# A change to a kernel

A Trainium2 kernel in raw Bass. Each change is traced through the code before it is run; then its result is given, and at the end why.

## The inputs

From the reference program:

~~~python
kernel_name = 'mk_macaron_d1_jaxref_r8_fdc018'
_drawn_inputs = setup_inputs
def setup_inputs(seed: int=0):
    np.random.seed(seed)
    _w = jnp.asarray
    def _L0_attn_setup():
        import jax, jax.numpy as jnp
        import numpy as np
        D_MODEL = 256
        N_HEADS = 16
        HEAD_DIM = D_MODEL // N_HEADS
        key = jax.random.key(seed)
        ks = jax.random.split(key, 5)
        b, l, d = (2, 256, D_MODEL)
        x = jax.random.normal(ks[0], (b, l, d), dtype=jnp.float32)
        s_qkv = 1.0 / np.sqrt(d)
        W_qkv = jax.random.uniform(ks[1], (3 * d, d), dtype=jnp.float32, minval=-s_qkv, maxval=s_qkv)
        b_qkv = jax.random.uniform(ks[2], (3 * d,), dtype=jnp.float32, minval=-s_qkv, maxval=s_qkv)
        W_out = jax.random.uniform(ks[3], (d, d), dtype=jnp.float32, minval=-s_qkv, maxval=s_qkv)
        b_out = jax.random.uniform(ks[4], (d,), dtype=jnp.float32, minval=-s_qkv, maxval=s_qkv)
        return {'x': x, 'W_qkv': W_qkv, 'b_qkv': b_qkv, 'W_out': W_out, 'b_out': b_out}
    _L0_attn_in = _L0_attn_setup()
    def _L0_ffn_setup():
        import jax, jax.numpy as jnp
        import numpy as np
        HIDDEN = 256
        N_EXPERTS = 8
        N_SHARED = 2
        TOP_K = 2
        MOE_FF = 176
        SHARED_FF = N_SHARED * MOE_FF
        SCALE = 2.5
        BATCH, SEQ = (2, 128)
        key = jax.random.key(seed)
        ks = jax.random.split(key, 8)
        s = 0.02
        return {'hidden_states': jax.random.normal(ks[0], (BATCH, SEQ, HIDDEN), jnp.float32), 'gate_w': jax.random.normal(ks[1], (N_EXPERTS, HIDDEN), jnp.float32) * s, 'shared_wg': jax.random.normal(ks[2], (SHARED_FF, HIDDEN), jnp.float32) * s, 'shared_wu': jax.random.normal(ks[3], (SHARED_FF, HIDDEN), jnp.float32) * s, 'shared_wd': jax.random.normal(ks[4], (HIDDEN, SHARED_FF), jnp.float32) * s, 'exp_wg': jax.random.normal(ks[5], (N_EXPERTS, MOE_FF, HIDDEN), jnp.float32) * s, 'exp_wu': jax.random.normal(ks[6], (N_EXPERTS, MOE_FF, HIDDEN), jnp.float32) * s, 'exp_wd': jax.random.normal(ks[7], (N_EXPERTS, HIDDEN, MOE_FF), jnp.float32) * s}
    _L0_ffn_in = _L0_ffn_setup()
    _d = {'L0_attn_x': _L0_attn_in['x'], 'L0_attn_W_qkv': _L0_attn_in['W_qkv'], 'L0_attn_b_qkv': _L0_attn_in['b_qkv'], 'L0_attn_W_out': _L0_attn_in['W_out'], 'L0_attn_b_out': _L0_attn_in['b_out'], 'L0_ffn_gate_w': _L0_ffn_in['gate_w'], 'L0_ffn_shared_wg': _L0_ffn_in['shared_wg'], 'L0_ffn_shared_wu': _L0_ffn_in['shared_wu'], 'L0_ffn_shared_wd': _L0_ffn_in['shared_wd'], 'L0_ffn_exp_wg': _L0_ffn_in['exp_wg'], 'L0_ffn_exp_wu': _L0_ffn_in['exp_wu'], 'L0_ffn_exp_wd': _L0_ffn_in['exp_wd']}
    _x0 = _d['L0_attn_x']
    _d['L0_attn_x'] = jax.random.normal(jax.random.fold_in(jax.random.key(seed), 1), (4, 1024, 256), dtype=_x0.dtype)
    del _x0
    return _d
def setup_inputs(seed=0):
    import zlib
    import numpy as np
    out = dict(_drawn_inputs(seed))
    spreads = {}
    factors = {'L0_ffn_shared_wg': 2.873,
     'L0_ffn_shared_wu': 2.839,
     'L0_ffn_shared_wd': 2.84,
     'L0_ffn_gate_w': 3.099,
     'L0_ffn_exp_wg': 2.689}
    for name, (base, spread) in spreads.items():
        noise = np.random.default_rng([zlib.crc32(name.encode()), seed]).standard_normal(out[name].shape)
        drawn = base * np.exp(spread * noise) if base else spread * noise
        out[name] = jnp.asarray(drawn.astype(out[name].dtype))
    for name, factor in factors.items():
        out[name] = (out[name] * factor).astype(out[name].dtype)
    return out
~~~

## The kernel

This version passes the check below. Parts that the changes do not touch are left out, as marked.

~~~python
from contextlib import ExitStack
import concourse.bass as bass
from concourse import mybir
ALU = mybir.AluOpType
ACT = mybir.ActivationFunctionType
AX = mybir.AxisListType
F32 = mybir.dt.float32
F32R = mybir.dt.float32r
BF16 = mybir.dt.bfloat16
I32 = mybir.dt.int32
U32 = mybir.dt.uint32
ds = bass.ds
P = 128
TOP_K = 2
PARTS = 3
# ... lines 16 to 18 left out
def steps(eng, total, unroll):
    for n in range(unroll):
        yield n, n
    with eng.Fori(1, total // unroll - 1) as i:
# ... lines 23 to 26 left out
def since(n, k):
    return not isinstance(n, int) or n >= k
# ... lines 29 to 37 left out
    def sem(name):
        made.append(nc.alloc_semaphore(f"{tag}_{name}"))
        return made[-1]
    stack.callback(clear)
    return sem
class Shapes:
    def __init__(self, x, w_up, w_down, gate):
        self.B, self.L, self.D = x.shape
        self.T = self.B * self.L
# ... lines 47 to 54 left out
        self.HD = 16
        self.HEADS = self.D // self.HD
        self.G = self.HEADS // 4
        assert self.NS == 2 and self.NC == 2 and 2 * self.FH == self.FF and P // 2 < self.FH <= P and self.NT % 4 == 0 and self.NJ % 4 == 0
def feed_forward(nc, tag, S, X, ST, MV, ident, w_up, w_down, w_shared, gate, xn_dram, y_dram, out_dram):
    D, NT, NU, NS, FF, E, NJ, FH = S.D, S.NT, S.NU, S.NS, S.FF, S.E, S.NJ, S.FH
    NG = NT * TOP_K
    with ExitStack() as ctx:
        def sb(name, shape, dt=F32):
            return ctx.enter_context(nc.sbuf_tensor(f"{tag}_{name}", shape, dt))
# ... lines 65 to 75 left out
        X2 = X[:, :, :].rearrange("p t d -> p (t d)")
        MV2 = MV[:, :, :].rearrange("p t s -> p (t s)")
        NW = NT // 4
        assert NW <= NU <= NW + 2
        with ExitStack() as c1:
            sem = semaphores(nc, c1, f"{tag}1")
            def sb1(name, shape, dt=F32):
                return c1.enter_context(nc.sbuf_tensor(f"{tag}1_{name}", shape, dt))
            def ps1(name, shape):
                return c1.enter_context(nc.psum_tensor(f"{tag}1_{name}", shape, F32))
# ... lines 86 to 100 left out
            SC = sb1("SC", [P, NT, E])
# ... lines 102 to 136 left out
            CH = NG // 8
# ... lines 138 to 181 left out
            block = c1.enter_context(nc.Block())
            @block.sync
            def _(sp):
                sp.dma_start(GW[:, :, :], gate.rearrange("(c p) e -> p c e", p=P)).then_inc(gate_in, 16)
                def load_unit(u):
                    b = u % 2
                    if u >= 2:
                        sp.wait_ge(split_w, u - 1)
                    sp.dma_start(stage[:, b, :].rearrange("p (c f) -> p c f", c=2),
                                 w_up[:, u, :].rearrange("(c p) f -> p c f", p=P)).then_inc(raw_in[b], 16)
                    for at, rows, dst in down_parts(u):
                        src = w_shared[at:at + rows, :] if u < NS else w_down[u - NS, at:at + rows, :]
                        sp.dma_start(stageD[0:rows, b, dst, :], src).then_inc(raw_in[b], 16)
# ... lines 195 to 198 left out
                for k in range(2):
                    sp.wait_ge(xn_out[k], 16 * (NW // 2))
# ... lines 201 to 289 left out
            def _(dve):
# ... lines 291 to 298 left out
                nc.vector.tensor_tensor(ADD[:, :], ident[0:2 * E, 0:E], ident[0:2 * E, E:2 * E], ALU.add)
# ... lines 300 to 302 left out
                for t in range(NT):
                    last = nc.vector.bn_aggr(MV[:, t, :], ST[:, t, :])
                link(last)
                nc.vector.tensor_scalar(RSTD[:, :], MV[:, :, 1], EPS, None, ALU.add).then_inc(rstd_in, 1)
# ... lines 307 to 337 left out
                src = SC
                wide = [P, NT, E]
                for k in range(TOP_K):
                    link(nc.vector.tensor_reduce(M12[:, k, :], src[:, :, :], AX.X, ALU.max))
                    link(nc.vector.tensor_tensor(EQ[:, :, :], src[:, :, :],
# ... lines 343 to 345 left out
                    link(nc.vector.tensor_reduce(PMAX[:, :], PR[:, :, :], AX.X, ALU.max))
                    link(nc.vector.tensor_tensor(OH[:, k, :, :], PR[:, :, :],
                                                 PMAX[:, :].unsqueeze(2).to_broadcast(wide), ALU.is_equal))
                    if k == 0:
                        link(nc.vector.scalar_tensor_tensor(SC2[:, :, :], OH[:, 0, :, :], -4.0, SC[:, :, :],
                                                            ALU.mult, ALU.add))
                        src = SC2
# ... lines 353 to 378 left out
                for k in range(TOP_K):
                    link(nc.vector.tensor_tensor(EQ[:, :, :], OH[:, k, :, :],
                                                 SLOT[:, :, :].rearrange("p e t -> p t e"), ALU.mult))
                    link(nc.vector.tensor_reduce(SL[:, k, :], EQ[:, :, :], AX.X, ALU.add))
# ... lines 383 to 393 left out
                link(nc.vector.tensor_reduce(UF[:, :], GE[:, :, :], AX.X, ALU.add))
                link(nc.vector.tensor_scalar(unit_i[:, :], UF[:, :], float(E - 1), float(NS), ALU.min, ALU.add))
                for n in range(8):
                    if n >= 2:
                        dve.wait_ge(tok_done, n - 1)
                    part = slice(n * CH, (n + 1) * CH)
                    nc.vector.tensor_tensor(EQT[:, n % 2, :, :],
                                            row_f[:, 0:NJ].unsqueeze(1).to_broadcast([P, CH, NJ]),
                                            TF[:, part].unsqueeze(2).to_broadcast([P, CH, NJ]),
                                            ALU.is_equal).then_inc(onehot, 1)
                    nc.vector.tensor_tensor(RSEL[:, n % 2, :, :],
                                            row_f[:, :].unsqueeze(1).to_broadcast([P, CH, P]),
                                            RF[:, part].unsqueeze(2).to_broadcast([P, CH, P]),
# ... lines 407 to 412 left out
            def _(pe):
                def transpose_x(w, k, i):
# ... lines 415 to 417 left out
                    for c in range(2):
                        last = nc.tensor.transpose(ps_x[i][:, c * P:(c + 1) * P], XN[:, k, i, c * P:(c + 1) * P],
                                                   ident[:, :])
# ... lines 421 to 459 left out
        expert_stage(nc, tag, S, ident, WUh, WUl, WDh, WDl, tok_u, unit_i, xn_dram, y_dram)
        shared_stage(nc, tag, S, X, ST, MV, RSTD, W12, slots_u, ident, WUh, WUl, WSh, WSl, y_dram, out_dram)
def split_passes(n_chunks):
    return [(c, a, b) for c in range(n_chunks) for a, b in ((0, 0), (0, 1), (1, 0))]
def expert_stage(nc, tag, S, ident, WUh, WUl, WDh, WDl, tok_u, unit_i, xn_dram, y_dram):
    D, FF, NU, NS, NJ, FH = S.D, S.FF, S.NU, S.NS, S.NJ, S.FH
    with ExitStack() as c2:
        def sb(name, shape, dt=F32):
            return c2.enter_context(nc.sbuf_tensor(f"{tag}2_{name}", shape, dt))
        def ps(name):
            return [c2.enter_context(nc.psum_tensor(f"{tag}2_{name}{i}", [P, 512], F32)) for i in range(2)]
        sem = semaphores(nc, c2, f"{tag}2")
# ... lines 472 to 491 left out
        block = c2.enter_context(nc.Block())
# ... lines 493 to 502 left out
        def _(sp):
            for j, k in steps(sp, NJ, 4):
                sp.wait_ge(y_copied, j + 1)
                sp.dma_start(y_dram[ds(j * P, P), :], YS[:, k, :]).then_inc(y_out[k], 16)
            for k in range(4):
                sp.wait_ge(y_out[k], 16 * (NJ // 4))
        @block.scalar
        def _(act):
            def y_copy(j, k):
                act.wait_ge(y_done, j + 1)
                if since(j, 4):
                    act.wait_ge(y_out[k], 16 * quarter(j, k))
# ... lines 515 to 563 left out
        def _(pe):
# ... lines 565 to 575 left out
            def transpose_x(j, k):
                pe.wait_ge(gathered[k % 4], 16 * (quarter(j, k % 4) + 1))
                for c in range(2):
                    last = nc.tensor.transpose(ps_x[k % 2][:, c * P:(c + 1) * P], XG[:, k % 4, c * P:(c + 1) * P],
                                               ident[:, :])
# ... lines 581 to 590 left out
            def transpose_h(j, k):
                pe.wait_ge(h_ready, j + 1)
                for c in range(2):
                    last = nc.tensor.transpose(ps_h[k % 2][0:FH, c * P:(c + 1) * P], H[:, k % 2, c * FH:(c + 1) * FH],
                                               ident[:, :])
# ... lines 596 to 622 left out
def quarter(n, k):
    return n // 4 if isinstance(n, int) else (n - k) // 4
def shared_stage(nc, tag, S, X, ST, MV, RSTD, W12, slots_u, ident, WUh, WUl, WSh, WSl, y_dram, out_dram):
    D, FF, NT, NS = S.D, S.FF, S.NT, S.NS
    HC = 3
    HF = NS * FF
    with ExitStack() as c3:
        def sb(name, shape, dt=F32):
            return c3.enter_context(nc.sbuf_tensor(f"{tag}3_{name}", shape, dt))
        def ps(name):
            return [c3.enter_context(nc.psum_tensor(f"{tag}3_{name}{i}", [P, 512], F32)) for i in range(2)]
        sem = semaphores(nc, c3, f"{tag}3")
# ... lines 635 to 640 left out
        ST2 = ST[:, :, :].rearrange("p t s -> p (t s)")
        ps_x, ps_u, ps_h, ps_y = ps("ps_x"), ps("ps_u"), ps("ps_h"), ps("ps_y")
        X2 = X[:, :, :].rearrange("p t d -> p (t d)")
        MV2 = MV[:, :, :].rearrange("p t s -> p (t s)")
# ... lines 645 to 663 left out
        block = c3.enter_context(nc.Block())
# ... lines 665 to 675 left out
        def _(sp):
            if out_dram is not None:
                for t, k in steps(sp, NT, 4):
                    sp.wait_ge(x_done, t + 1)
                    sp.dma_start(out_dram[ds(t * P, P), :], X2[:, ds(t * D, D)]).then_inc(stored, 16)
                sp.wait_ge(stored, 16 * NT)
# ... lines 682 to 706 left out
        def _(dve):
# ... lines 708 to 721 left out
            def add_expert(t, k, c):
                x_t = X2[:, ds(t * D, D)]
                if c == 0:
                    dve.wait_ge(gathered[k], 32 * (quarter(t, k) + 1))
# ... lines 726 to 773 left out
        def _(pe):
            W_up, W_down = (WUh, WUl), (WSh, WSl)
            def transpose_x(t, k):
# ... lines 777 to 779 left out
                for c in range(2):
                    last = nc.tensor.transpose(ps_x[k % 2][:, c * P:(c + 1) * P],
                                               XN[:, k, c * P:(c + 1) * P], ident[:, :])
# ... lines 783 to 793 left out
            def transpose_h(t, k):
                pe.wait_ge(h_ready, 2 * t + 2)
                for c in range(HC):
                    last = nc.tensor.transpose(ps_h[k % 2][:, c * P:(c + 1) * P], H[:, k % 2, c * P:(c + 1) * P],
                                               ident[:, :])
# ... lines 799 to 803 left out
                plan = split_passes(HC)
                for i, (c, a, b) in enumerate(plan):
                    rows = min(P, HF - c * P)
                    last = nc.tensor.matmul(ps_y[k % 2][:, 0:D], hs[a][0:rows, k % 2, c * P:(c + 1) * P],
                                            W_down[b][0:rows, c, :], start=i == 0, stop=i == len(plan) - 1)
                last.then_inc(y_done, 1)
            transpose_x(0, 0)
            pe.wait_ge(zeroed, 1)
            for t, k in steps(pe, NT, 4):
                up(t, k, 0)
                if until(t, 1, NT):
                    transpose_x(t + 1, (k + 1) % 4)
                if since(t, 1):
                    transpose_h(t - 1, (k - 1) % 4)
                up(t, k, 1)
                if since(t, 2):
                    down(t - 2, (k - 2) % 4)
            transpose_h(NT - 1, 3)
            down(NT - 2, 2)
            down(NT - 1, 3)
def attention(nc, S, X, ST, MV, ident, w_qkv, b_qk, b_v, w_out, b_out):
    with ExitStack() as ctx:
# ... lines 826 to 835 stand in the diff
    assert G == 4
    NW = S.T // W
    with ExitStack() as c:
        def sb(name, shape, dt=F32):
            return c.enter_context(nc.sbuf_tensor(f"p_{name}", shape, dt))
        def ps(name, n=2):
            return [c.enter_context(nc.psum_tensor(f"p_{name}{i}", [P, 512], F32)) for i in range(n)]
        sem = semaphores(nc, c, "p")
        WR = sb("WR", [P, 2, 3 * D])
        Wh = sb("Wh", [P, 2, 3 * D], F32R)
        Wl = sb("Wl", [P, 2, 3 * D], F32R)
        BQK = sb("BQK", [P, G])
        BV = sb("BV", [P, D])
        RSTD = sb("RSTD", [P, NT])
        XN = sb("XN", [P, 4, D])
        xs = [sb("xh", [P, 2, 2, W], F32R), sb("xl", [P, 2, 2, W], F32R)]
        QK = sb("QK", [P, G, PARTS, W], BF16)
        REST = sb("REST", [P, 2, W])
        ps_x, ps_qk, ps_v = ps("ps_x"), ps("ps_qk"), ps("ps_v")
        X2 = X[:, :, :].rearrange("p t d -> p (t d)")
        MV2 = MV[:, :, :].rearrange("p t s -> p (t s)")
        V2 = V[:, :, :, :].rearrange("p t h e -> p (t h e)")
        weights_in = sem("weights_in")
        weights_hi = sem("weights_hi")
        weights = sem("weights")
        ones = sem("ones")
        chain = sem("chain")
        rstd_in = sem("rstd_in")
        rstd_out = sem("rstd_out")
        xn_ready = sem("xn_ready")
        xT_done = sem("xT_done")
        xh_done = sem("xh_done")
        xl_done = sem("xl_done")
        qk_done = sem("qk_done")
        part1_done = sem("part1_done")
        rest_done = sem("rest_done")
# ... lines 872 to 877 stand in the diff
        block = c.enter_context(nc.Block())
        @block.sync
        def _(sp):
            sp.dma_start(WR[:, :, :], w_qkv.rearrange("(c p) f -> p c f", p=P)).then_inc(weights_in, 16)
            sp.dma_start(BQK[:, :], b_qk).then_inc(weights_in, 16)
# ... lines 883 to 890 stand in the diff
                             QK[:, g, :, :]).then_inc(qk_out[g], 16)
# ... lines 892 to 903 stand in the diff
                                        ALU.subtract).then_inc(part3_done, 1)
        @block.scalar
        def _(act):
            act.wait_ge(rstd_in, 1)
            nc.scalar.activation(RSTD[:, :], RSTD[:, :], ACT.Sqrt).then_inc(rstd_out, 1)
            act.wait_ge(weights_in, 48)
            for c in (1, 0):
                nc.scalar.activation(Wh[:, c, :], WR[:, c, :], ACT.Copy).then_inc(weights_hi, 1)
            def x_high(w, k, i):
                act.wait_ge(xT_done, 4 * w + i + 1)
                if i == 0 and since(w, 2):
                    act.wait_ge(v_done, 4 * w - 4)
                nc.scalar.activation(xs[0][:, k, :, i * P:(i + 1) * P],
                                     ps_x[i % 2][:, 0:D].rearrange("p (c n) -> p c n", c=2),
                                     ACT.Copy).then_inc(xh_done, 1)
            def part_2(n, g):
                act.wait_ge(rest_done, n + 1)
                nc.scalar.activation(QK[:, g, 1, :], REST[:, g % 2, :], ACT.Copy).then_inc(part2_done, 1)
            for i in range(4):
                x_high(0, 0, i)
            for w, k in steps(act, NW, 2):
                for g in range(G):
                    if until(w, 1, NW):
                        x_high(w + 1, 1 - k, g)
                    act.wait_ge(qk_done, G * w + g + 1)
                    if since(w, 1):
                        act.wait_ge(qk_out[g], 16 * w)
                    nc.scalar.activation(QK[:, g, 0, :], ps_qk[g % 2][:, :], ACT.Identity,
                                         bias=BQK[:, g:g + 1]).then_inc(part1_done, 1)
                    if g >= 1 or since(w, 1):
                        part_2(G * w + g - 1, (g - 1) % G)
            part_2(G * NW - 1, G - 1)
        @block.vector
        def _(dve):
# ... lines 938 to 942 left out
            for t in range(NT):
                last = nc.vector.bn_aggr(MV[:, t, :], ST[:, t, :])
            link(last)
            nc.vector.tensor_scalar(RSTD[:, :], MV[:, :, 1], EPS, None, ALU.add).then_inc(rstd_in, 1)
# ... lines 947 to 949 left out
            dve.wait_ge(ones, 1)
# ... lines 951 to 965 left out
            nc.vector.tensor_tensor(Wl[:, 0, :], WR[:, 0, :], Wh[:, 0, :].bitcast(F32),
                                    ALU.subtract).then_inc(weights, 1)
# ... lines 968 to 970 left out
            for w, k in steps(dve, NW, 2):
                for g in range(G):
                    if g + 1 < G and until(w, 1, NW):
                        normalise(w + 1, g + 1)
                    if g + 1 == G and until(w, 2, NW):
# ... lines 976 to 978 left out
                    dve.wait_ge(part1_done, G * w + g + 1)
                    if g >= 2 or since(w, 1):
                        dve.wait_ge(part3_done, G * w + g - 1)
# ... lines 982 to 985 left out
                    nc.vector.tensor_tensor(
                        V2[:, ds(t * (HEADS * (HD + 1)), HEADS * (HD + 1))]
                        .rearrange("p (h e) -> p h e", h=HEADS)[:, :, 0:HD],
                        ps_v[g % 2][:, 0:D].rearrange("p (h e) -> p h e", h=HEADS),
                        BV[:, :].rearrange("p (h e) -> p h e", h=HEADS), ALU.add).then_inc(v_copied, 1)
        @block.tensor
        def _(pe):
            Ws = (Wh, Wl)
            def transpose_x(w, i):
                pe.wait_ge(xn_ready, 4 * w + i + 1)
                if i >= 2 or since(w, 1):
                    pe.wait_ge(xl_done, 4 * w + i - 1)
                for c in range(2):
                    last = nc.tensor.transpose(ps_x[i % 2][:, c * P:(c + 1) * P],
                                               XN[:, i, c * P:(c + 1) * P], ident[:, :])
                last.then_inc(xT_done, 1)
            for i in range(4):
                transpose_x(0, i)
            pe.wait_ge(weights, 2)
            for w, k in steps(pe, NW, 2):
                pe.wait_ge(xl_done, 4 * w + 4)
                for g in range(G):
                    if until(w, 1, NW):
                        transpose_x(w + 1, g)
                    if g >= 2 or since(w, 1):
                        pe.wait_ge(rest_done, G * w + g - 1)
                    for i, (c, a, b) in enumerate(split_passes(2)):
                        wt = Ws[a][:, c, 2 * g * GF:2 * (g + 1) * GF]
                        last = nc.tensor.matmul(ps_qk[g % 2][:, :], wt, xs[b][:, k, c, :], start=i == 0, stop=i == 5)
                    last.then_inc(qk_done, 1)
                    if g >= 2 or since(w, 1):
                        pe.wait_ge(v_copied, 4 * w + g - 1)
                    for i, (c, a, b) in enumerate(split_passes(2)):
# ... lines 1019 to 1025 stand in the diff
    W = 512
# ... lines 1027 to 1033 stand in the diff
    SCALE = float(HD) ** -0.5
    NEG = -1e30
    B_STEPS = [(hf, i) for hf in range(2) for i in range(4 * hf + 4)]
    NB = len(B_STEPS)
    DIAGONAL = [n for n, (hf, i) in enumerate(B_STEPS) if i >= 4 * hf]
    A_UNITS = []
    for i in range(NQ):
        for s in range(1 + i // 4):
            keys = min((i + 1) * P - s * W, W)
            wide = W // keys
            A_UNITS += [(i, s, h, min(wide, GH - h), keys) for h in range(0, GH, wide)]
    NA = len(A_UNITS)
    A_AFTER = ((0, 2, 0, 1), (1, 2, 0, 1), (2, 0, 0, 1), (0, 1, 1, 0), (1, 1, 0, 1), (1, 0, 1, 3),
               (1, 2, 1, 0), (0, 0, 4, 0), (0, 0, 1, 0), (1, 2, 0, 0), (0, 0, 2, 2), (0, 0, 2, 0))
    V_AFTER = ((0, 0, 0, 1), (1, 0, 0, 0), (1, 0, 0, 1), (0, 0, 0, 0), (0, 1, 0, 0), (0, 0, 1, 0),
               (0, 1, 0, 0), (1, 0, 0, 1), (0, 0, 0, 1), (0, 0, 0, 1), (0, 0, 0, 0), (0, 1, 0, 0))
    V_LATE = 2
    OUT_0, OUT_1, MAX_AT = (8, 0), (4, 3), (8, 0)
    COPY_0, COPY_1 = (5, 2), (1, 1)
    MAX_N = MAX_AT[0]
    UNITS = [(n, h) for n in range(NB) for h in range(GH)]
    AHEAD = NA - 27
    a_order = [(1, v) for v in range(AHEAD, NA)] + [(2, v) for v in range(AHEAD)]
    v_order = [(1, n) for n in range(NB - V_LATE, NB)] + [(0, n) for n in range(NB - V_LATE)]
    A_AT, V_AT, USES = {}, {}, []
# ... lines 1059 to 1066 left out
    def slot_use(g, k, what, ahead, index=0):
        at = USES.index((what, ahead, index))
        if not isinstance(g, int):
            return FIRST - 1 + NU * g + at, (FIRST - 1 + NU * k + at) % SLOTS_A
        q = FIRST + sum(0 <= n + use[1] < NG for n in range(g + 1) for use in USES[:at if n == g else NU])
        return q, q % SLOTS_A
    def a_slot(g, k, v):
        if isinstance(g, int) and g * NA + v < NA + AHEAD:
            q = v + g * (NA + 1)
            return q, q % SLOTS_A
        ahead = 1 if v >= AHEAD else 2
        return slot_use(g - ahead, (k - ahead) % 4, "a", ahead, v)
    def max_slot(g, k):
        if isinstance(g, int) and g == 0:
            return NA, NA % SLOTS_A
        return slot_use(g - 1, (k - 1) % 4, "max", 1)
    def out_slot(g, k, hf):
        return slot_use(g + hf, (k + hf) % 4, "out", -hf, hf)
    RING = 3
    SLOTS = 6
    LOAD = 2 * len(PAIRS) * 16
    PLACE = PARTS * 16
    assert GH == 4 and D // G == 64 and GH * NB % RING == 0 and NB * 2 % SLOTS == 0 and NB == 2 * len(PAIRS)
    assert not a_order and not v_order and NU == NA + 3 and sum(map(sum, A_AFTER)) == NA
    with ExitStack() as c:
        def sb(name, shape, dt=F32):
            return c.enter_context(nc.sbuf_tensor(f"s_{name}", shape, dt))
        def ps(name, shape):
            return c.enter_context(nc.psum_tensor(f"s_{name}", shape, F32))
# ... lines 1096 to 1103 stand in the diff
        NM = sb("NM", [P, GH * NQ])
        NMT = sb("NMT", [GH * NQ, P])
        NMR = sb("NMR", [GH * NQ, P])
        NMS = sb("NMS", [GH * NQ, PARTS, P], BF16)
        OS = sb("OS", [P, W])
        RC = sb("RC", [P, 2, 4, GH])
        identb = sb("identb", [P, P], BF16)
        zero_b = sb("zero_b", [P, GH, P], BF16)
        neg = sb("neg", [P, GH, P], BF16)
        ps_a = [ps(f"ps_a{i}", [P, W]) for i in range(SLOTS_A)]
        ps_b = [ps(f"ps_b{i}", [P, W]) for i in range(RING)]
        ps_o = ps("ps_o", [P, W])
        ATT2 = ATT[:, :, :].rearrange("p t d -> p (t d)")
# ... lines 1117 to 1123 stand in the diff
        slot_read = sem("slot_read")
        max_ready = sem("max_ready")
        maxT_done = sem("maxT_done")
        max1_done = sem("max1_done")
        rest_done = sem("rest_done")
        max2_done = sem("max2_done")
        max3_done = sem("max3_done")
        max_rows = ring("max_rows", 4)
        b_done = sem("b_done")
        exp_done = sem("exp_done")
        masked = sem("masked")
        pv_done = sem("pv_done")
        o_copied = sem("o_copied")
        oT_done = sem("oT_done")
        recip = sem("recip")
        block = c.enter_context(nc.Block())
        def turn(g, k, back):
# ... lines 1141 to 1168 stand in the diff
        def _(pool):
            nc.gpsimd.memset(zero_b[:, :, :], 0.0).then_inc(consts, 1)
            pool.wait_ge(consts, 1)
            nc.gpsimd.affine_select(out=neg[:, :, :], in_=zero_b[:, :, :], compare_op=ALU.is_ge, fill=NEG, base=0,
                                    pattern=[[0, GH], [-1, P]], channel_multiplier=1).then_inc(consts, 1)
            nc.gpsimd.tensor_copy(identb[:, :], ident[:, :]).then_inc(consts, 1)
            def split_max(g):
                pool.wait_ge(slot_read, max_slot(g, g % 4)[0] + 1)
                if g >= 1:
                    pool.wait_ge(max_rows[(g - 1) % 4], PLACE * ((g - 1) // 4 + 1))
                nc.gpsimd.tensor_copy(NMS[:, 0, :], NMT[:, :]).then_inc(max1_done, 1)
                pool.wait_ge(max1_done, g + 1)
                nc.gpsimd.tensor_tensor(NMR[:, :], NMT[:, :], NMS[:, 0, :], ALU.subtract).then_inc(rest_done, 1)
                pool.wait_ge(rest_done, g + 1)
                nc.gpsimd.tensor_copy(NMS[:, 1, :], NMR[:, :]).then_inc(max2_done, 1)
                pool.wait_ge(max2_done, g + 1)
                nc.gpsimd.tensor_tensor(NMS[:, 2, :], NMR[:, :], NMS[:, 1, :], ALU.subtract).then_inc(max3_done, 1)
            def prepare(g):
                if g >= 4:
                    pool.wait_ge(pv_done, NB * (g - 3))
                batch = V2[:, ds(g // G * NQ, NQ), g % G * GH * V1:(g % G + 1) * GH * V1]
                nc.gpsimd.tensor_copy(VG[g % 4][:, :, :], batch).then_inc(values, 1)
# ... lines 1191 to 1193 left out
            for g in range(NG):
                k = g % 4
                for n in range(NB):
                    if n in DIAGONAL:
                        for pair in range(2):
                            u = 2 * n + pair
                            pool.wait_ge(exp_done, GH * NB * g + 2 * u + 2)
# ... lines 1201 to 1209 left out
        def _(act):
            def copy_output(g, hf):
                act.wait_ge(pv_done, NB * g + (4 if hf == 0 else NB))
                if hf == 1 or since(g, 1):
                    act.wait_ge(oT_done, 2 * g + hf)
                nc.scalar.activation(OS[:, :], ps_o[:, :], ACT.Copy).then_inc(o_copied, 1)
            for g, k in steps(act, NG, 4):
                for n, h in UNITS:
                    hf, i = B_STEPS[n]
                    lo = max(0, i * P - hf * W)
                    u = GH * n + h
                    act.wait_ge(b_done, GH * NB * g + u + 1)
                    if h == 0 and (n >= SLOTS // 2 or since(g, 1)):
                        act.wait_ge(pv_done, NB * g + n + 1 - SLOTS // 2)
                    nc.scalar.activation(PR[:, u // 2 % SLOTS, u % 2, 0:W - lo], ps_b[u % RING][:, lo:W], ACT.Exp,
                                         scale=SCALE).then_inc(exp_done, 1)
                    if (n, h) == COPY_0:
                        copy_output(g, 0)
                    if (n, h) == COPY_1 and since(g, 1):
                        copy_output(g - 1, 1)
            copy_output(NG - 1, 1)
        @block.vector
# ... lines 1232 to 1239 stand in the diff
                if v == 0 and since(g, 1):
                    dve.wait_ge(max_ready, g)
                dve.wait_ge(a_done, NA * g + v + 1)
                _, slot = a_slot(g, k, v)
                nc.vector.tensor_reduce(MX[:, h:h + heads, i, s],
                                        ps_a[slot][:, 0:heads * keys].rearrange("p (h n) -> p h n", h=heads),
                                        AX.X, ALU.max).then_inc(slot_read, 1)
            def combine(g, k):
                dve.wait_ge(slot_read, a_slot(g, k, NA - 1)[0] + 1)
                if since(g, 1):
                    dve.wait_ge(maxT_done, g)
                nc.vector.tensor_reduce(NM[:, :].rearrange("p (h i) -> p h i", h=GH), MX[:, :, :, :], AX.X,
                                        ALU.max, negate=True).then_inc(max_ready, 1)
            def copy_max(g, k):
                dve.wait_ge(maxT_done, g + 1)
                if since(g, 1):
                    dve.wait_ge(max3_done, g)
                nc.vector.tensor_copy(NMT[:, :], ps_a[max_slot(g, k)[1]][0:GH * NQ, 0:P]).then_inc(slot_read, 1)
            def normalise(g, k, hf):
                turned = ps_a[out_slot(g, k, hf)[1]][:, :].rearrange("p (j h r) -> p j h r", j=4, h=GH)
                dve.wait_ge(oT_done, 2 * g + hf + 1)
                nc.vector.reciprocal(RC[:, hf, :, :], turned[:, :, :, HD]).then_inc(recip, 1)
                dve.wait_ge(recip, 2 * g + hf + 1)
                half_rows = ATT2[:, ds((quarter(g, k) * NQ + 4 * hf) * D, 4 * D)].rearrange("p (j d) -> p j d", j=4)
                nc.vector.tensor_tensor(
                    half_rows[:, :, k * GF:(k + 1) * GF].rearrange("p j (h e) -> p j h e", h=GH),
                    turned[:, :, :, 0:HD], RC[:, hf, :, :].unsqueeze(3).to_broadcast([P, 4, GH, HD]),
                    ALU.mult).then_inc(slot_read, 1)
            for v in range(NA):
                a_unit(0, 0, v)
            combine(0, 0)
            copy_max(0, 0)
            for v in range(AHEAD):
                a_unit(1, 1, v)
            for g, k in steps(dve, NG, 4):
                for at in UNITS:
                    if at == OUT_1 and since(g, 1):
                        normalise(*turn(g, k, 1), 1)
                    if at == OUT_0:
                        normalise(g, k, 0)
                    if at == MAX_AT and until(g, 1, NG):
                        copy_max(g + 1, (k + 1) % 4)
                    for ahead, v in A_AT[at]:
                        if until(g, ahead, NG):
                            a_unit(g + ahead, (k + ahead) % 4, v)
                            if v == NA - 1:
                                combine(g + 1, (k + 1) % 4)
            normalise(NG - 1, 3, 1)
        @block.tensor
        def _(pe):
            def a_unit(g, k, v):
# ... lines 1291 to 1298 stand in the diff
                    scores = ps_a[slot][:, 0:heads * keys].rearrange("p (h n) -> p h n", h=heads)
                    for strip in STRIPS:
                        nc.tensor.matmul(scores[strip, :, keys - P:keys], identb[:, strip], neg[:, 0:heads, :],
                                         start=True, stop=False, skip_group_check=True)
                for h in range(h0, h0 + heads):
                    at = (h - h0) * keys
                    for strip in STRIPS:
                        last = nc.tensor.matmul(ps_a[slot][strip, at:at + keys],
                                                QO[k][0:R, h, i * P + strip.start:i * P + strip.stop],
                                                KO[k][0:R, h, s * W:s * W + keys], start=not diagonal,
                                                stop=True, skip_group_check=True)
                last.then_inc(a_done, 1)
            def turn_max(g, k):
                q, slot = max_slot(g, k)
                pe.wait_ge(max_ready, g + 1)
                pe.wait_ge(slot_read, q + 1 - SLOTS_A)
                nc.tensor.transpose(ps_a[slot][0:GH * NQ, 0:P], NM[:, :], ident[:, :]).then_inc(maxT_done, 1)
            def b_unit(g, k, n, h):
                hf, i = B_STEPS[n]
# ... lines 1318 to 1327 stand in the diff
                    last = nc.tensor.matmul(ps_b[u % RING][strip, lo:W],
                                            KO[k][0:RM, h, i * P + strip.start:i * P + strip.stop],
                                            QO[k][0:RM, h, hf * W + lo:(hf + 1) * W], start=True, stop=True)
                last.then_inc(b_done, 1)
            def v_step(g, k, n):
                hf, i = B_STEPS[n]
                lo = max(0, i * P - hf * W)
                if n == 0:
                    pe.wait_ge(values, g + 1)
                if i == 0 and (n > 0 or since(g, 1)):
                    pe.wait_ge(o_copied, 2 * g + hf)
                pe.wait_ge(exp_done, GH * NB * g + GH * (n + 1))
                if n in DIAGONAL:
                    pe.wait_ge(masked, 2 * len(DIAGONAL) * g + 2 * DIAGONAL.index(n) + 2)
                for h in range(GH):
                    last = nc.tensor.matmul(ps_o[32 * h:32 * h + V1, lo:W], VG[k][:, i, h * V1:(h + 1) * V1],
                                            PR[:, (2 * n + h // 2) % SLOTS, h % 2, 0:W - lo],
                                            start=i == 0, stop=i == 4 * hf + 3, skip_group_check=True)
                last.then_inc(pv_done, 1)
            def turn_output(g, k, hf):
                q, slot = out_slot(g, k, hf)
                pe.wait_ge(o_copied, 2 * g + hf + 1)
                pe.wait_ge(slot_read, q + 1 - SLOTS_A)
                for j in range(4):
                    last = nc.tensor.transpose(ps_a[slot][:, j * P:(j + 1) * P], OS[:, j * P:(j + 1) * P], ident[:, :])
# ... lines 1353 to 1360 left out
            for g, k in steps(pe, NG, 4):
                for at in UNITS:
                    b_unit(g, k, *at)
                    for back, n in V_AT[at]:
                        if since(g, back):
                            v_step(*turn(g, k, back), n)
                    if at == OUT_1 and since(g, 1):
                        turn_output(*turn(g, k, 1), 1)
                    if at == OUT_0:
                        turn_output(g, k, 0)
                    if at == MAX_AT and until(g, 1, NG):
                        turn_max(g + 1, (k + 1) % 4)
                    for ahead, v in A_AT[at]:
                        if until(g, ahead, NG):
                            a_unit(g + ahead, (k + ahead) % 4, v)
            for n in range(NB - V_LATE, NB):
                v_step(NG - 1, 3, n)
            turn_output(NG - 1, 3, 1)
def output_stage(nc, S, X, ST, ident, w_out, b_out, x_dram):
    D, NT = S.D, S.NT
    with ExitStack() as c:
        def sb(name, shape, dt=F32):
            return c.enter_context(nc.sbuf_tensor(f"o_{name}", shape, dt))
        def ps(name):
            return [c.enter_context(nc.psum_tensor(f"o_{name}{i}", [P, 512], F32)) for i in range(4)]
        sem = semaphores(nc, c, "o")
# ... lines 1387 to 1391 left out
        ST2 = ST[:, :, :].rearrange("p t s -> p (t s)")
        ps_x, ps_y = ps("ps_x"), ps("ps_y")
        X2 = X[:, :, :].rearrange("p t d -> p (t d)")
        XI = sb("XI", [P, NT, D])
        XI2 = XI[:, :, :].rearrange("p t d -> p (t d)")
        x_tiles = x_dram.rearrange("(t p) d -> p t d", p=P)
# ... lines 1398 to 1400 left out
        weights = sem("weights")
# ... lines 1402 to 1409 left out
        block = c.enter_context(nc.Block())
        @block.sync
        def _(sp):
            sp.dma_start(WR[:, :, :], w_out.rearrange("(c p) f -> p c f", p=P)).then_inc(weights_in, 16)
            sp.dma_start(BO[:, :], b_out.rearrange("(a f) -> a f", a=1).to_broadcast([P, D])).then_inc(weights_in, 16)
            for w in range(NW):
                tiles = slice(4 * w, 4 * w + 4)
                sp.dma_start(XI[:, tiles, :], x_tiles[:, tiles, :]).then_inc(x_in[w], 16)
# ... lines 1418 to 1445 left out
        def _(dve):
            dve.wait_ge(weights_in, 32)
            nc.vector.tensor_copy(Ws[0][:, :, :], WR[:, :, :]).then_inc(weights, 1)
            dve.wait_ge(weights, 1)
            nc.vector.tensor_tensor(Ws[1][:, :, :], WR[:, :, :], Ws[0][:, :, :].bitcast(F32),
                                    ALU.subtract).then_inc(weights, 1)
# ... lines 1452 to 1458 left out
            for t, k in steps(dve, NT, 4):
# ... lines 1460 to 1463 left out
                if k == 0:
                    dve.wait_ge(biased, quarter(t, k) + 1)
# ... lines 1466 to 1473 left out
        def _(pe):
            def transpose_x(t, k):
                pe.wait_ge(row_ready, t + 1)
                for c in range(2):
                    last = nc.tensor.transpose(ps_x[k][:, c * P:(c + 1) * P], AT[:, k, c * P:(c + 1) * P], ident[:, :])
# ... lines 1479 to 1481 left out
            pe.wait_ge(weights, 2)
# ... lines 1483 to 1492 left out
def macaron(nc, x, w_up, w_down, w_shared, gate, w_qkv, b_qk, b_v, w_out, b_out, out):
    S = Shapes(x, w_up, w_down, gate)
    x_rows = x.rearrange("b l d -> (b l) d")
    out_rows = out.rearrange("b l d -> (b l) d")
    with ExitStack() as ctx:
        xn_dram = nc.dram_tensor("xn_scratch", (S.T, S.D), F32, kind="Internal").ap()
        y_dram = nc.dram_tensor("y_scratch", (S.NJ * P, S.D), F32, kind="Internal").ap()
        X = ctx.enter_context(nc.sbuf_tensor("X", [P, S.NT, S.D], F32))
        ST = ctx.enter_context(nc.sbuf_tensor("ST", [P, S.NT, 6], F32))
        MV = ctx.enter_context(nc.sbuf_tensor("MV", [P, S.NT, 2], F32))
        ident = ctx.enter_context(nc.sbuf_tensor("ident", [P, P], F32))
# ... lines 1504 to 1506 left out
        def tiles(n):
            return slice(n * S.NT // 4, (n + 1) * S.NT // 4)
        ident_done = nc.alloc_semaphore("ident_done")
        with nc.Block() as block:
            @block.sync
            def _(sp):
                for n in range(4):
                    sp.dma_start(X[:, tiles(n), :], x_tiles[:, tiles(n), :]).then_inc(x_in[n], 16)
            @block.vector
            def _(dve):
                for n in range(4):
                    dve.wait_ge(x_in[n], 16)
                    for t in range(S.NT)[tiles(n)]:
                        last = nc.vector.bn_stats(ST[:, t, :], X[:, t, :])
# ... lines 1521 to 1523 left out
            def _(pool):
                nc.gpsimd.memset(ident[:, :], 0.0).then_inc(ident_done, 1)
                pool.wait_ge(ident_done, 1)
                nc.gpsimd.affine_select(out=ident[:, :], in_=ident[:, :], compare_op=ALU.not_equal, fill=1.0,
                                        base=0, pattern=[[-1, P]], channel_multiplier=1).then_inc(ident_done, 1)
                pool.wait_ge(ident_done, 2)
        feed_forward(nc, "f1", S, X, ST, MV, ident, w_up, w_down, w_shared, gate, xn_dram, y_dram, None)
        attention(nc, S, X, ST, MV, ident, w_qkv, b_qk, b_v, w_out, b_out)
        feed_forward(nc, "f2", S, X, ST, MV, ident, w_up, w_down, w_shared, gate, xn_dram, y_dram, out_rows)
def kernel(**inputs):
# ... lines 1534 to 1542 left out
    laid = {
# ... lines 1544 to 1548 left out
        "w_qkv": np.concatenate([a["attn_W_qkv"][:2 * d].reshape(2, 4, 2, 2, -1, d).transpose(1, 0, 2, 4, 3, 5)
                                 .reshape(2 * d, d), a["attn_W_qkv"][2 * d:]]).T,
        "b_qk": a["attn_b_qkv"][:2 * d].reshape(2, 4, 2, 2, -1).transpose(0, 2, 4, 3, 1).reshape(-1, 4),
        "b_v": a["attn_b_qkv"].reshape(3, -1)[2],
# ... lines 1553 to 1565 left out
~~~

## The check

Each version is built for the chip and then run in the instruction-level simulator with its race detector on. The run must end, and the outputs must be finite and agree with the reference within bounds. A version can fail by a data race, a semaphore race, a deadlock, NaN or inf, wrong values, a read of memory that it has not written, or a refusal by the build. The simulator fills memory that was never written with NaN and refuses most reads of bytes that still belong to an earlier tile.

## Change 1, to the kernel above

~~~diff
--- before.py
+++ after.py
@@ -826,10 +826,21 @@
         V = ctx.enter_context(nc.sbuf_tensor("V", [P, S.NT, S.HEADS, S.HD + 1], F32))
         qk_dram = nc.dram_tensor("qk_scratch", (S.B, S.G, PARTS, P, S.L), BF16, kind="Internal").ap()
         x_dram = nc.dram_tensor("x_scratch", (S.T, S.D), F32, kind="Internal").ap()
-        project_stage(nc, S, X, ST, MV, ident, w_qkv, b_qk, b_v, V, qk_dram, x_dram)
-        softmax_stage(nc, S, ident, V, X, qk_dram)
+        QO = [ctx.enter_context(nc.sbuf_tensor(f"QO{i}", [P, S.HEADS // S.G, S.L], BF16)) for i in range(4)]
+        KO = [ctx.enter_context(nc.sbuf_tensor(f"KO{i}", [P, S.HEADS // S.G, S.L], BF16)) for i in range(4)]
+        project_stage(nc, S, X, ST, MV, ident, w_qkv, b_qk, b_v, V, QO, KO, qk_dram, x_dram)
+        softmax_stage(nc, S, ident, V, X, QO, KO, qk_dram)
         output_stage(nc, S, X, ST, ident, w_out, b_out, x_dram)
-def project_stage(nc, S, X, ST, MV, ident, w_qkv, b_qk, b_v, V, qk_dram, x_dram):
+PAIRS = ((0, 0), (0, 1), (1, 0), (1, 1), (0, 2), (2, 0))
+EARLY = 3
+def load_operand(eng, S, QO, KO, qk_dram, g, n, done):
+    HD, GF = S.HD, S.D // S.G
+    part, (q, kk) = n // 2, PAIRS[n // 2]
+    operand, src, at = (QO, q, 0) if n % 2 == 0 else (KO, kk, GF)
+    eng.dma_start(operand[g % 4][part * HD:(part + 1) * HD, :, :].rearrange("e (h c) l -> e h c l", h=2),
+                  qk_dram[g // S.G, g % S.G, src, at:at + GF, :]
+                  .rearrange("(h e c) l -> e h c l", h=2, c=2)).then_inc(done, 16)
+def project_stage(nc, S, X, ST, MV, ident, w_qkv, b_qk, b_v, V, QO, KO, qk_dram, x_dram):
     D, NT, HD, HEADS, G, L = S.D, S.NT, S.HD, S.HEADS, S.G, S.L
     GF = D // G
     W = 4 * P
@@ -872,6 +883,7 @@
         part2_done = sem("part2_done")
         part3_done = sem("part3_done")
         x_out = sem("x_out")
+        early_in = sem("early_in")
         qk_out = [sem(f"qk_out{i}") for i in range(G)]
         v_done = sem("v_done")
         v_copied = sem("v_copied")
@@ -883,8 +895,13 @@
             sp.dma_start(BV[:, :], b_v.rearrange("(a f) -> a f", a=1)
                          .to_broadcast([P, D])).then_inc(weights_in, 16)
             sp.dma_start(x_dram.rearrange("(t p) d -> p t d", p=P), X[:, :, :]).then_inc(x_out, 16)
+            loads = [(g, n) for g in range(EARLY) for n in range(2 * len(PAIRS))]
             for n in range(NW * G):
                 w, g = n // G, n % G
+                for at, m in loads[3 * (n - 10):3 * (n - 9)] if n >= 10 else ():
+                    if m == 0:
+                        sp.wait_ge(qk_out[at], 32)
+                    load_operand(sp, S, QO, KO, qk_dram, at, m, early_in)
                 cols = slice(w % 2 * W, (w % 2 + 1) * W)
                 sp.wait_ge(part3_done, n + 1)
                 sp.dma_start(qk_dram[w // 2, g, :, :, cols].rearrange("t p l -> p t l"),
@@ -892,12 +909,17 @@
             for i in range(G):
                 sp.wait_ge(qk_out[i], 16 * NW)
             sp.wait_ge(x_out, 16)
+            sp.wait_ge(early_in, 16 * len(loads))
         @block.gpsimd
         def _(pool):
             nc.gpsimd.memset(V[:, :, :, HD:HD + 1], 1.0).then_inc(ones, 1)
             pool.wait_ge(weights_hi, 1)
             nc.gpsimd.tensor_tensor(Wl[:, 1, :], WR[:, 1, :], Wh[:, 1, :].bitcast(F32),
                                     ALU.subtract).then_inc(weights, 1)
+            pool.wait_ge(weights, 2)
+            for k in range(4):
+                nc.gpsimd.memset(KO[k][len(PAIRS) * HD:len(PAIRS) * HD + PARTS, :, :], 1.0).then_inc(ones, 1)
+                pool.wait_ge(ones, k + 2)
             for n in range(NW * G):
                 pool.wait_ge(part2_done, n + 1)
                 nc.gpsimd.tensor_tensor(QK[:, n % G, 2, :], REST[:, n % 2, :], QK[:, n % G, 1, :],
@@ -1019,7 +1041,7 @@
                         last = nc.tensor.matmul(ps_v[g % 2][:, 0:D], xs[a][:, k, c, g * P:(g + 1) * P],
                                                 Ws[b][:, c, 2 * D:3 * D], start=i == 0, stop=i == 5)
                     last.then_inc(v_done, 1)
-def softmax_stage(nc, S, ident, V, ATT, qk_dram):
+def softmax_stage(nc, S, ident, V, ATT, QO, KO, qk_dram):
     D, NT, HD, HEADS, G, L = S.D, S.NT, S.HD, S.HEADS, S.G, S.L
     NG = S.B * G
     NQ = L // P
@@ -1027,7 +1049,6 @@
     GH = HEADS // G
     GF = D // G
     V1 = HD + 1
-    PAIRS = ((0, 0), (0, 1), (1, 0), (1, 1), (0, 2), (2, 0))
     R = len(PAIRS) * HD
     RM = R + PARTS
     STRIPS = [slice(j * P // 4, (j + 1) * P // 4) for j in range(4)]
@@ -1096,8 +1117,6 @@
         sem = semaphores(nc, c, "s")
         def ring(name, n):
             return [sem(f"{name}{i}") for i in range(n)]
-        QO = [sb(f"QO{i}", [P, GH, L], BF16) for i in range(4)]
-        KO = [sb(f"KO{i}", [P, GH, L], BF16) for i in range(4)]
         VG = [sb(f"VG{i}", [P, NQ, GH * V1]) for i in range(4)]
         PR = sb("PR", [P, SLOTS, 2, W])
         MX = sb("MX", [P, GH, NQ, 2])
@@ -1117,7 +1136,6 @@
         V2 = V[:, :, :, :].rearrange("p t h e -> p t (h e)")
         consts = sem("consts")
         presets = sem("presets")
-        ones = sem("ones")
         values = sem("values")
         operands = ring("operands", 4)
         a_done = sem("a_done")
@@ -1141,28 +1159,18 @@
             return g - back, (k - back) % 4
         @block.sync
         def _(sp):
-            def load(g, n):
-                k = g % 4
-                part, (q, kk) = n // 2, PAIRS[n // 2]
-                operand, src, at = (QO[k], q, 0) if n % 2 == 0 else (KO[k], kk, GF)
-                sp.dma_start(operand[part * HD:(part + 1) * HD, :, :].rearrange("e (h c) l -> e h c l", h=2),
-                             qk_dram[g // G, g % G, src, at:at + GF, :]
-                             .rearrange("(h e c) l -> e h c l", h=2, c=2)).then_inc(operands[k], 16)
             def place_max(g):
                 k = g % 4
                 for r, ready in enumerate((max1_done, max2_done, max3_done)):
                     sp.wait_ge(ready, g + 1)
                     sp.dma_start(QO[k][R + r:R + r + 1, :, :], NMS[:, r, :]).then_inc(max_rows[k], 16)
-            for g in range(3):
-                for n in range(NB):
-                    load(g, n)
             place_max(0)
             for g in range(NG):
                 for n in range(NB):
                     if g + 3 < NG:
                         if NB * g + n > 0:
                             sp.wait_ge(pv_done, NB * g + n)
-                        load(g + 3, n)
+                        load_operand(sp, S, QO, KO, qk_dram, g + 3, n, operands[(g + 3) % 4])
                     if n == MAX_N and g + 1 < NG:
                         place_max(g + 1)
         @block.gpsimd
@@ -1232,8 +1240,6 @@
         def _(dve):
             nc.vector.memset(ps_o[:, :], 0.0)
             nc.vector.memset(MX[:, :, :, :], -3e38).then_inc(presets, 1)
-            for k in range(4):
-                nc.vector.memset(KO[k][R:RM, :, :], 1.0).then_inc(ones, 1)
             dve.wait_ge(presets, 1)
             def a_unit(g, k, v):
                 i, s, h, heads, keys = A_UNITS[v]
@@ -1291,8 +1297,8 @@
                 i, s, h0, heads, keys = A_UNITS[v]
                 diagonal = s == i // 4
                 q, slot = a_slot(g, k, v)
-                if v == 0:
-                    pe.wait_ge(operands[k], LOAD * (quarter(g, k) + 1))
+                if v == 0 and since(g, EARLY):
+                    pe.wait_ge(operands[k], LOAD * (quarter(g, k) + (k >= EARLY)))
                 if not isinstance(g, int) or q >= SLOTS_A:
                     pe.wait_ge(slot_read, q + 1 - SLOTS_A)
                 if diagonal:
@@ -1318,10 +1324,7 @@
                 lo = max(0, i * P - hf * W)
                 u = GH * n + h
                 if u == 0:
-                    pe.wait_ge(operands[k], LOAD * (quarter(g, k) + 1))
                     pe.wait_ge(max_rows[k], PLACE * (quarter(g, k) + 1))
-                    if not since(g, 4):
-                        pe.wait_ge(ones, g + 1)
                 if u >= RING or since(g, 1):
                     pe.wait_ge(exp_done, GH * NB * g + u + 1 - RING)
                 for strip in STRIPS:
~~~

### Trace

1. Hunks in order.
- `attention`: `QO`, `KO` (eight bf16 tensors, [128, 4, 1024]) are allocated beside `V` and passed to both stages.
- Module level: `PAIRS`, `EARLY = 3` and `load_operand` are added.
- Project stage: new semaphore `early_in`. SP interleaves 36 early loads from n = 10 and waits for `early_in` at the end. Pool memsets `KO[k][96:99]` on `ones`, after a wait on `weights`.
- Softmax stage: local `PAIRS`, `QO`, `KO`, `ones` and the DVE memsets go. SP no longer loads groups 0 to 2. The `operands` count in `a_unit` changes. `b_unit` loses its `operands` and `ones` waits.

2. Does the longer life of `QO`/`KO` fit? Each is 4·1024·2 = 8192 B per partition, eight make 65536. Persistent: X 32768, ST 768, MV 256, ident 512, V 32·16·17·4 = 34816. That is 134656 B with the operands. Project adds WR, Wh, Wl 18432, BQK 16, BV 1024, RSTD 128, XN 4096, xh/xl 16384, QK 12288, REST 4096, which is 56464. Total 191120 B, about 187 KiB. The Trainium skill's SBUF page gives about 208 KiB usable, so some 20 KiB remain. The softmax total does not grow. The output stage adds XI 32768 and small weights and rings. Its remaining buffers are left out, but about 45 KiB is free after XI.

3. Which early loads are issued when? NW = 4096/512 = 8 and G = 4, so n runs 0..31. `loads` has 3·12 = 36 entries. n = 10 takes entries 0..2, n = 21 takes 33..35, and n = 22 takes an empty slice. m == 0 falls at entry 0 (n = 10, at = 0), entry 12 (n = 14, at = 1) and entry 24 (n = 18, at = 2). All 36 are issued, and `early_in` ends at 576, which is exactly `16 * len(loads)`.

4. Does `sp.wait_ge(qk_out[at], 32)` prove that batch 0 has landed? `qk_out[0]` is raised by the stores n = 0, 4, 8. Store 8 is issued before n = 10, so could its partial increments fill the count? Before ACT writes `QK[:, 0, 0, :]` at w = 2 it runs `act.wait_ge(qk_out[g], 16 * w)`, that is 32. Store 8 waits for `part3_done` 9, which follows that ACT write through part 1, the rest and part 3. Stores 0 and 4 are therefore complete before store 8 starts. The same chain covers at = 1 (stores 1, 5 before 9 and 13) and at = 2 (2, 6 before 10 and 14). Both the semaphore and the DRAM read are ordered. Those stores were issued earlier on SP, so this wait cannot deadlock.

5. Do the loads read finished bytes only? Groups 0..2 read `qk_dram[0, g]`. Stores with w = 0, 1 write `qk_dram[0]`, in columns 0..511 and 512..1023, and w ≥ 2 write batches 1..3. Source rows are `at:at + 64` with at 0 or 64. The rearrangement is the former one, with 16 destination partitions per part and rows 0..95 in all.

6. Is the shared `early_in` ambiguous? It has one wait, for the full sum of all its DMAs, so no subset satisfies it. The wait stands before the block ends and before the semaphores are cleared.

7. The Pool memsets raise `ones`, on which DVE has `dve.wait_ge(ones, 1)`. Could a KO memset satisfy it in place of the V memset? Pool first waits for `weights` 2. `weights` has two increments, Pool's own `Wl[:, 1]` and DVE's `Wl[:, 0]`, and the DVE one stands after `dve.wait_ge(ones, 1)` in DVE's program. No KO memset starts before DVE has passed. After that, `ones` goes 2, 3, 4, 5, each followed by its wait `k + 2`, so the last one is also complete before the clear.

8. Can Pool's wait on `weights` hang? DVE's increment needs `WR` and `Wh`, which come from SP and ACT. Pool's earlier contribution needs `weights_hi` 1. Pool's part-3 work starts later and only w loops depend on it; PE, ACT and DVE need no part 3 before their loops in the printed lines. DVE's lines 951 to 965 are left out. No printed cycle exists.

9. Are the memsets legal and disjoint? Rows 96..98 start at partition 96, in SBUF, in bf16. Early loads write rows 0..95 of the same tensors, so there is no overlap. All four k are covered, KO[3] included, which receives group 3 in the softmax stage.

10. The new `operands` count. Groups 0, 1, 2 skip the wait, and their data are in before the project block ends. Group 3, k = 3: 192·(0 + 1) = 192, the first load on `operands[3]`. Group 4, k = 0: quarter 1 + 0 gives 192, and group 4 is now the first to raise `operands[0]`. Group 7, k = 3: 384. Group 8, k = 0: 384. Group 14, k = 2: 3·192 = 576, with loads 6, 10, 14 on it. Group 15, k = 3: 768, with 3, 7, 11, 15. Inside the rolled loop g is symbolic and `since` is true, while k is a Python integer that indexes `QO[k]`, so the boolean adds 0 or 1. All symbolic groups are at least 4.

11. `b_unit` lost its operand wait. Who covers group g? PE itself waits at `a_unit` v = 0. `a_order` starts the (2, v) list at v = 0, so that unit is issued on PE two groups earlier. Group 3's wait thus falls in iteration 1, before `b_unit(3, …)`. An earlier wait on the same sequencer covers later PE instructions. The max rows keep `max_rows`.

12. Removed `ones` waits: the memsets are complete at Pool's `ones` 5 inside the previous block, which ends before softmax starts. Removing DVE's memsets leaves `presets` in place, and the `ps_o` memset still precedes the MX memset and all later DVE signals on a strict FIFO engine.

13. Does load recycling still hold? `load_operand(…, g + 3, n, operands[(g + 3) % 4])` keeps `pv_done` ≥ 12g + n. For g = 0, n = 0 it writes slot 3, which only the Pool memset had touched, in other rows. For g = 1 it needs `pv_done` 12, which is all of group 0, before slot 0 is overwritten. Group 3's `a_unit` waits for 192 at the same place in PE's order as before, so no new cycle appears.

14. No fault was found. The riskiest access is the early read of `qk_dram` beside stores still in flight, closed by `sp.wait_ge(qk_out[at], 32)` together with ACT's `16 * w` wait. The second is the reuse of `ones`, closed by `pool.wait_ge(weights, 2)`. The forecast is that the version passes, with the left-out DVE lines as the remaining uncertainty.

Verdict before the run: it passes the check (chance of passing: 88 in 100).

### Result

The version passed the check. It also gave the right result on a Trainium2 chip.

## Why change 1 passed

A near version failed with a semaphore race:

~~~text
SemaphoreRace: Pool (I-5791) waits for semaphore $108 p_weights >= 1, which can be met by Pool (I-5789) (incremented it to 1) and also by DVE (I-6135) (incremented it to 2): on hardware the wait may pass after either.
~~~

From that version to this one:

~~~diff
--- before.py
+++ after.py
@@ -917,5 +917,5 @@
             nc.gpsimd.tensor_tensor(Wl[:, 1, :], WR[:, 1, :], Wh[:, 1, :].bitcast(F32),
                                     ALU.subtract).then_inc(weights, 1)
-            pool.wait_ge(weights, 1)
+            pool.wait_ge(weights, 2)
             for k in range(4):
                 nc.gpsimd.memset(KO[k][len(PAIRS) * HD:len(PAIRS) * HD + PARTS, :, :], 1.0).then_inc(ones, 1)
~~~

The easiest place to break is the Pool queue of the project stage. The new `KO` memsets raise `ones`, the semaphore that DVE's `dve.wait_ge(ones, 1)` already uses for the `V` memset. `pool.wait_ge(weights, 2)` keeps them apart. `weights` has two increments, Pool's for `Wl[:, 1, :]` and DVE's for `Wl[:, 0, :]`, and DVE's stands after its `ones` wait. At 2 both have come, so only the `V` memset can meet that wait.

The near version waited for 1. Its message names exactly this: the Pool wait on `p_weights >= 1` can be met by Pool (I-5789) or by DVE (I-6135). Nothing orders the two increments, so passing at 1 does not show which one came. It could pass after Pool's own increment, before DVE has passed its `ones` wait. Whether `ones` would then be reported was not run.

The rule comes from the message: a wait must not be one that different unordered increments can meet. A wait for the full sum has no such choice.

The early loads hold by `sp.wait_ge(qk_out[at], 32)`, with the third store ordered behind ACT's `act.wait_ge(qk_out[g], 16 * w)` at w = 2.

The trace in hindsight. The forecast was right. Step 7 decided it: it lists both increments of `weights`, puts DVE's after `dve.wait_ge(ones, 1)`, and so orders the KO memsets. It does not go on to say that a wait for 1 would itself be ambiguous. Steps 3 and 4 hold on recount: 36 loads over n = 10 to 21, and the first two stores of each group complete before the third starts. The result settles the doubt of step 8 about the left-out DVE lines, since the run ended, and confirms the fit that step 2 forecast, since the build accepted the kernel.

To carry over. When new instructions reuse a semaphore that another engine waits on, check that their increments are ordered after the increments which that engine's wait counts, or find the wait that holds them back until that engine has passed. If that wait's own semaphore has increments from two unordered engines, check that it asks for their full sum, or that each increment it does not count is ordered after the wait or after the increments it counts.
